# A change to a kernel

A Trainium2 kernel in raw Bass. Each change is traced through the code before it is run; then its result is given, and at the end why.

## The inputs

From the reference program:

~~~python
kernel_name = 'mk_early_fusion_d1_tok_img768_r4_90fc40'
~~~

The reference program's inputs, by name, type and shape:

~~~text
x: float32 [8, 96, 96, 3]
txt: float32 [8, 128, 192]
L0_tok_W_proj: float32 [768, 192]
L0_tok_b_proj: float32 [192]
L0_tok_cls_token: float32 [1, 1, 192]
L0_tok_pos_embedding: float32 [37, 192]
L0_attn_qkv_w: float32 [576, 192]
L0_attn_qkv_b: float32 [576]
L0_attn_out_w: float32 [192, 192]
L0_attn_out_b: float32 [192]
L0_ffn_weights_in: float32 [21, 192]
L0_ffn_weights_out: float32 [21, 192]
~~~

## The kernel

This version passes the check below. Parts that the changes do not touch are left out, as marked.

~~~python
from contextlib import ExitStack
import concourse.bass as bass
from concourse import mybir
ALU = mybir.AluOpType
ACT = mybir.ActivationFunctionType
F32 = mybir.dt.float32
BF16 = mybir.dt.bfloat16
F32R = mybir.dt.float32r
AX_X = mybir.AxisListType.X
B = 8
IMG = 37
TXT = 128
S = IMG + TXT
D = 192
H, HD = 12, 16
HALF, HH = D // 2, H // 2
KC = 6
STRIDE = 8
KT = (S + STRIDE - 1) // STRIDE
KI = (IMG + STRIDE - 1) // STRIDE
IB = 3
NODES = 21
EPS = 1e-5
SCALE = HD ** -0.5
DX = D + NODES
WX = 3 * D + NODES
SLOTS = 1 + TXT
TILES = ([("txt", b, 1) for b in range(0, 4)] + [("img", 0, 3), ("img", 3, 3), ("img", 6, 2)]
         + [("txt", b, 1) for b in range(4, 8)])
N = len(TILES)
PATCH_LOADS = [(0, 1), (1, 2), (2, 4), (4, 6)]
TEXTS = [n for n in range(N) if TILES[n][0] == "txt"]
IMAGES = [n for n in range(N) if TILES[n][0] == "img"]
TEXT_RUNS = [(0, 0, 4), (7, 4, 4)]
RUNS = [(0, 1, 2, 3), (4,), (5,), (6,), (7, 8, 9, 10)]
TURNS = [(0, 1), (2, 3), (4,), (5,), (6,), (7, 8), (9, 10)]
TAILS = [(0, 7), (7, 10), (10, 11)]
OUT_SETS = [[(0, 1), (2, 3), (4, 5), (6,)], [(7, 8), (9,)], [(10,)]]
ADDS = [(g, s) for g in range(len(TAILS)) for s in OUT_SETS[g]]
ROW_LEVEL5 = NODES
ROW_LEVEL6 = ROW_LEVEL5 + 11
ROW_REST = ROW_LEVEL6 + 5
ROWS = ROW_REST + 1
def rows(n):
    kind, _, count = TILES[n]
    return TXT if kind == "txt" else IMG * count
def keys(n):
    kind, _, count = TILES[n]
    return KT if kind == "txt" else KI * count
RANGES = ["x0", "x1", "im"]
PARTS = ["k0", "k1", "v0", "v1", "q0", "q1"]
def qkv(r, parts=PARTS):
    return [("qkv", r, p) for p in parts]
FRONT = (qkv("x0", ["k0", "k1"]) + [("turn", 2), ("turn", 3), ("turn", 4)] + qkv("x0", ["v0", "v1"])
         + qkv("im", ["k0", "k1", "v0", "v1"]) + [("turn", 5), ("turn", 6), ("means",)] + qkv("x0", ["q0", "q1"])
         + [("gain",)] + qkv("im", ["q0", "q1"]) + [("dots", 0)])
UNITS_AT = {
    0: qkv("x1", ["k0", "k1"]) + [("logits", 0, 4)],
    1: [("vbd", 0, 2), ("vbd", 2, 2)] + qkv("x1", ["q0"]),
    2: qkv("x1", ["q1"]) + [("logits", 4, 3)],
    3: qkv("x1", ["v0"]) + [("vbd", 4, 2), ("vbd", 6, 1)],
    4: qkv("x1", ["v1"]),
    5: [("logits", 7, 4)],
    6: [("vbd", 7, 2)],
    8: [("vbd", 9, 2)],
}
for step in range(N - 1):
    UNITS_AT.setdefault(step, []).append(("dots", step + 1))
UNITS = [u for u in FRONT if u[0] != "turn"] + [u for s in sorted(UNITS_AT) for u in UNITS_AT[s]]
PREPARE_AT = {2: [("qk", 0)], 3: [("qk", 1)], 5: [("spread", 4), ("spread", 5)], 6: [("spread", 6)],
              7: [("spread", 7)]}
LAG_VALUES, LAG_PROJECT = 1, 2
STEPS = N + LAG_PROJECT
VECTOR_READS = ("dots", "means")
RING = 2
def out_of_bank(unit):
    return sum(1 for u in UNITS[:UNITS.index(unit) + 1] if u[0] not in VECTOR_READS)
def vbd_unit(n):
    return [u for u in UNITS if u[0] == "vbd" and u[1] <= n < u[1] + u[2]][0]
def logits_unit(n):
    return [u for u in UNITS if u[0] == "logits" and u[1] <= n < u[1] + u[2]][0]
def range_of(n):
    kind, first, _ = TILES[n]
    return "im" if kind == "img" else "x0" if first < 4 else "x1"
def spreads(n):
    _, first, _ = TILES[n]
    return {"x0": 4 + first + 1, "im": 12, "x1": 12 + 2 * (first - 4 + 1)}[range_of(n)]
def normalised(n):
    return sum(1 if TILES[i][0] == "txt" else 2 for i in range(n + 1))
def build(nc, patch_in, emb_in, txt, wqkv, bqkv, wo, wo_rows_in, wout,
          ident_d, identb_d, mask_txt_d, mask_img_d, mask_end_d, head_cols_d,
          out):
    with ExitStack() as ctx:
        def sb(name, shape, dt=F32):
            return ctx.enter_context(nc.sbuf_tensor(name, shape, dt))
        def sem(name):
            return ctx.enter_context(nc.semaphore(name))
        ident = sb("ident", [128, 128])
        identb = sb("identb", [128, 128], BF16)
        mask_txt = sb("mask_txt", [TXT, H * (KT + 2)], BF16)
        mask_img = sb("mask_img", [IB * IMG, H * (IB * KI + 2)], BF16)
        mask_end = sb("mask_end", [rows(IMAGES[-1]), H * (keys(IMAGES[-1]) + 2)], BF16)
        head_cols = sb("head_cols", [HALF, HH])
        patch_sb = sb("patch_sb", [128, KC, B * IMG + D])
        emb_sb = sb("emb_sb", [IMG + 2, B * IMG + D])
        wqkv_sb = sb("wqkv_sb", [HALF, 2, WX])
        wqkv_hi = sb("wqkv_hi", [HALF, 2, WX], F32R)
        wqkv_lo = sb("wqkv_lo", [HALF, 2, WX], F32R)
        bqkv_sb = sb("bqkv_sb", [HALF, 6])
        wo_sb = sb("wo_sb", [HALF + 1, 2, DX])
        wo_rows = sb("wo_rows", [HALF, 2, 2, HALF + 1])
        win_centred = sb("win_centred", [HALF, 2, NODES])
        average = sb("average", [HALF, HALF])
        wout_sb = sb("wout_sb", [ROWS, D])
        h = sb("h", [128, N, DX])
        xn = sb("xn", [128, N, D])
        h2 = sb("h2", [128, N, DX])
        st1 = sb("st1", [128, N, 6])
        mv1 = sb("mv1", [128, N, 2])
        rs1 = sb("rs1", [128, N])
        dev1 = sb("dev1", [128, N])
        st2 = sb("st2", [128, N, 6])
        mv2 = sb("mv2", [128, N, 2])
        rs2 = sb("rs2", [128, N])
        expo = sb("expo", [128, N])
        xnT_x = [sb(f"xnT_x_{part}", [HALF, 2, B, TXT], F32R) for part in ("hi", "lo")]
        xnT_i = [sb(f"xnT_i_{part}", [HALF, 2, B * IMG], F32R) for part in ("hi", "lo")]
        lgT_x = sb("lgT_x", [HALF + NODES, B, TXT])
        lgT_i = sb("lgT_i", [HALF + NODES, B * IMG])
        q_x = sb("q_x", [HALF, 2, B, TXT])
        q_i = sb("q_i", [HALF, 2, B * IMG])
        kv_x = sb("kv_x", [HALF, 4, B, SLOTS])
        kv_i = sb("kv_i", [HALF, 4, 1 + B * IMG])
        qk_x = sb("qk_x", [HALF, 2, 2, B, TXT])
        qk_i = sb("qk_i", [HALF, 2, 2, B * IMG])
        spread_x = sb("spread_x", [HALF, B, 4, HH, KT])
        spread_i = sb("spread_i", [HALF, 4, B, HH, KI])
        vbd = sb("vbd", [HH * KT, N, 2, HALF])
        sc = sb("sc", [128, N, H * (KT + 2)])
        ps = sb("ps", [128, RING, 2, HH * KT])
        bandp = sb("bandp", [128, N, 2, H])
        pb = sb("pb", [128, RING, 2, D])
        mx = sb("mx", [128, N, H])
        sm = sb("sm", [128, N, H])
        rsm = sb("rsm", [128, N, H])
        pT = sb("pT", [HH * KT, RING, 2, 128])
        dots = sb("dots", [128, N, 2, H])
        bandv = sb("bandv", [HALF, RING, 2, 2, 128])
        oT = sb("oT", [HALF + 1, RING, 2, 128])
        gl = sb("gl", [128, N, NODES])
        on = sb("on", [128, N, NODES])
        co = sb("co", [128, N, ROWS])
        coT = sb("coT", [ROWS, N, 128])
        bank = [ctx.enter_context(nc.psum_tensor(f"bank{i}", [128, 512], F32)) for i in range(8)]
        R = bank[0:2]
        B_SC, B_BAND, B_PT, B_PV, B_PROJ, B_FF = bank[2:8]
        B_EMB = [B_PV, B_PROJ, B_FF]
        B_LN = [B_SC, B_BAND, B_PT]
        ld_ident, ld_masks, ld_heads, ld_emb = sem("ld_ident"), sem("ld_masks"), sem("ld_heads"), sem("ld_emb")
        ld_patch = [sem(f"ld_patch{i}") for i in range(len(PATCH_LOADS))]
        ld_txt = [sem(f"ld_txt{i}") for i in range(len(TEXT_RUNS))]
        ld_wqkv, ld_wo, ld_ff = sem("ld_wqkv"), sem("ld_wo"), sem("ld_ff")
        expo_set, pads_set, small_set, ones_set = sem("expo_set"), sem("pads_set"), sem("small_set"), sem("ones_set")
        emb_done, emb_out = sem("emb_done"), sem("emb_out")
        stats1, moments1, eps1, rstd1 = sem("stats1"), sem("moments1"), sem("eps1"), sem("rstd1")
        w_hi, w_lo = sem("w_hi"), sem("w_lo")
        xn_ready, xnT_psum = sem("xn_ready"), sem("xnT_psum")
        xnT_hi, xnT_lo = sem("xnT_hi"), sem("xnT_lo")
        unit_done = sem("unit_done")
        unit_out, befores_set = sem("unit_out"), sem("befores_set")
        dots_ready, dots_added = sem("dots_ready"), sem("dots_added")
# ... lines 172 to 184 left out
        def tokens(text, image, n):
            _, first, count = TILES[n]
            if TILES[n][0] == "txt":
                return text[:, first] if len(text.shape) == 3 else text[:, :, first]
            cols = slice(first * IMG, (first + count) * IMG)
            return image[:, cols] if len(image.shape) == 2 else image[:, :, cols]
        def turned_tokens(i, part):
            tiles = TURNS[i]
            n, b = tiles[0], B_LN[i % len(B_LN)][0:HALF, :]
            if len(tiles) == 2:
                first = TILES[n][1]
                return xnT_x[part][:, :, first:first + 2, :], b.rearrange("p (b g t) -> p g b t", b=2, g=2)
            return tokens(xnT_x[part], xnT_i[part], n), two(b, n)
        def strided(view, dims):
            return bass.AP(view.tensor, view.offset, [tuple(view.ap[0])] + [tuple(d) for d in dims])
        def values(n):
            _, first, _ = TILES[n]
            if TILES[n][0] == "txt":
                return strided(kv_x[:, 2, first, 0:1], [(1, 2), (B * SLOTS, 2), (1, TXT)])
            return strided(kv_i[:, 2, first * IMG:first * IMG + 1], [(1, 2), (1 + B * IMG, 2), (1, rows(n))])
        def scores(buf, n):
            k = keys(n) + 2
            return buf[0:rows(n), 0:H * k].rearrange("p (h k) -> p h k", h=H)
        def half_heads(view, half, lo, hi):
            return view[:, half * HH:(half + 1) * HH, lo:hi]
        def per_head(view, k):
            return view.unsqueeze(2).broadcast_to([view.shape[0], H, k])
        def two(view, n, cols=128):
            return view[:, 0:2 * cols].rearrange("p (g t) -> p g t", g=2)[:, :, 0:rows(n)]
        def ff_place(n):
            for tiles_of, banks in zip(OUT_SETS, ((B_SC, B_PT, B_BAND, R[0]), (B_PV, B_PROJ), (R[1],))):
                for b, tiles in zip(banks, tiles_of):
                    if n in tiles:
                        return b, D * tiles.index(n)
        def co_banks(g):
            return (R, R[1:2], [B_FF])[g]
        def qk_operands(r, half, w):
            if r == "im":
                return qk_i[:, w, half], q_i[:, half], kv_i[:, half, 1 - w:1 - w + B * IMG]
            b = 4 * RANGES.index(r)
            return (qk_x[:, w, half, b:b + 4], q_x[:, half, b:b + 4], kv_x[:, half, b:b + 4, 1 - w:1 - w + TXT])
        def turned(g):
            return sum((hi - lo + 3) // 4 for lo, hi in TAILS[:g + 1])
        block = ctx.enter_context(nc.Block())
        @block.sync
        def _(sp):
# ... lines 231 to 239 left out
            for i, (_, tiles) in enumerate(ADDS):
                sp.wait_ge(res_ready, i + 1)
                a, m = tiles[0], rows(tiles[0])
                sp.dma_start(out[0:m, a:a + len(tiles), :], h2[0:m, a:a + len(tiles), 0:D]).then_inc(stored, 16)
            sp.wait_ge(stored, 16 * len(ADDS))
        @block.gpsimd
        def _(pool):
# ... lines 247 to 254 left out
            def inverse_deviation(rs, raised, mv, tiles, eps_sem, rstd_sem, count):
                nc.gpsimd.tensor_scalar(raised[:, tiles], mv[:, tiles, 1], EPS, None, ALU.add).then_inc(eps_sem, 1)
                pool.wait_ge(eps_sem, count)
                nc.gpsimd.tensor_tensor(rs[:, tiles], raised[:, tiles], expo[:, tiles], ALU.pow).then_inc(rstd_sem, 1)
            for i, tiles in enumerate(RUNS):
                pool.wait_ge(moments1, tiles[-1] + 1)
                inverse_deviation(rs1, dev1, mv1, slice(tiles[0], tiles[-1] + 1), eps1, rstd1, i + 1)
            pool.wait_ge(rstd1, len(RUNS))
            nc.gpsimd.tensor_tensor(dev1[:, :], dev1[:, :], rs1[:, :], ALU.mult).then_inc(dev_ready, 1)
            def befores():
                pool.wait_ge(unit_out, out_of_bank(("qkv", "im", "v1")))
                nc.gpsimd.tensor_copy(kv_x[:, :, :, 0], kv_i[:, :, IMG::IMG]).then_inc(befores_set, 1)
            def products(r, half):
                pool.wait_ge(unit_out, out_of_bank(("qkv", r, f"q{half}")))
                for w in range(2):
                    o, q, k = qk_operands(r, half, w)
                    nc.gpsimd.tensor_tensor(o, q, k, ALU.mult).then_inc(qk_ready[r], 1)
            def head_mask(m):
                return head_cols[:, :].unsqueeze(1).unsqueeze(3).broadcast_to([HALF, 4, HH, m])
            def spread_images():
                for p in range(4):
                    nc.gpsimd.tensor_tensor(
                        spread_i[:, p],
                        strided(kv_i[:, p, 1:2], [(IMG, B), (0, HH), (STRIDE, KI)]),
                        head_cols[:, :].unsqueeze(1).unsqueeze(3).broadcast_to([HALF, B, HH, KI]),
                        ALU.mult).then_inc(spread_ready, 1)
            def spread_image_keys(b):
                nc.gpsimd.tensor_tensor(
                    spread_x[:, b, :, :, 0:KI],
                    strided(kv_i[:, 0, 1 + b * IMG:2 + b * IMG], [(1 + B * IMG, 4), (0, HH), (STRIDE, KI)]),
                    head_mask(KI), ALU.mult).then_inc(spread_ready, 1)
            def spread_text_keys(b):
                first_text = STRIDE * KI - IMG
                nc.gpsimd.tensor_tensor(
                    spread_x[:, b, :, :, KI:KT],
                    strided(kv_x[:, 0, b, 1 + first_text:2 + first_text],
                            [(B * SLOTS, 4), (0, HH), (STRIDE, KT - KI)]),
                    head_mask(KT - KI), ALU.mult).then_inc(spread_ready, 1)
# ... lines 293 to 309 left out
            def band_sum(n):
                pool.wait_ge(band_parts, n + 1)
                nc.gpsimd.tensor_tensor(bandv[:, n % RING, 1, :, 0:rows(n)], bandv[:, n % RING, 1, :, 0:rows(n)],
                                        bandv[:, n % RING, 0, :, 0:rows(n)], ALU.add).then_inc(band_ready, 1)
            pool.wait_ge(ld_heads, 16)
            pool.wait_ge(pads_set, 1)
            pool.wait_ge(unit_out, out_of_bank(("qkv", "x0", "v1")))
            for b in range(4):
                spread_text_keys(b)
# ... lines 319 to 322 left out
            for s in range(STEPS):
                if 0 <= s - LAG_VALUES < N:
                    band_sum(s - LAG_VALUES)
                if s < N:
                    normalise(s)
                for what, i in PREPARE_AT.get(s, []):
                    if what == "spread":
                        pool.wait_ge(unit_out, out_of_bank(("qkv", "x1", "v1")))
                        spread_text_keys(i)
                        spread_image_keys(i)
                    else:
                        if i == 0:
                            pool.wait_ge(befores_set, 1)
                        products("x1", i)
                for g, (lo, hi) in enumerate(TAILS):
                    if s == hi - 1 + LAG_PROJECT:
# ... lines 339 to 341 left out
        def _(act):
# ... lines 343 to 348 left out
            act.dma_start(mask_txt[:, :], mask_txt_d).then_inc(ld_masks, 16)
            act.dma_start(mask_img[:, :], mask_img_d).then_inc(ld_masks, 16)
            act.dma_start(mask_end[:, :], mask_end_d).then_inc(ld_masks, 16)
            def xnT_out(i):
                act.wait_ge(xnT_psum, i + 1)
                dst, src = turned_tokens(i, 0)
                nc.scalar.activation(dst, src, ACT.Copy).then_inc(xnT_hi, 1)
            def unit_evict(u):
                what = UNITS[u]
                act.wait_ge(unit_done, u + 1)
                if what[0] == "vbd":
                    _, n, count = what
                    k = HH * keys(n)
                    nc.scalar.activation(vbd[0:k, n:n + count, :, :].rearrange("p t g f -> p (t g f)"),
                                         R[u % 2][0:k, 0:count * D], ACT.Copy).then_inc(unit_out, 1)
                    return
                if what[0] == "gain":
                    nc.scalar.activation(wo_sb[:, :, D:DX], R[u % 2][0:HALF + 1, 0:2 * NODES]
                                         .rearrange("p (g n) -> p g n", g=2), ACT.Copy).then_inc(unit_out, 1)
                    return
                if what[0] == "logits":
                    _, n, count = what
                    act.wait_ge(dev_ready, 1)
                    for i in range(count):
                        m = rows(n + i)
                        last = nc.scalar.activation(h[0:m, n + i, D:DX], R[u % 2][0:m, i * NODES:(i + 1) * NODES],
                                                    ACT.Copy, scale=dev1[0:m, n + i:n + i + 1])
                    last.then_inc(unit_out, 1)
                    return
                _, r, p = what
                g = int(p[1])
                part = "qkv".index(p[0]) * 2 + g
                if r == "im":
                    dst = q_i[:, g] if p[0] == "q" else kv_i[:, part - 2, 1:]
                    src = R[u % 2][0:HALF, 0:B * IMG]
                else:
                    b = 4 * RANGES.index(r)
                    dst = q_x[:, g, b:b + 4] if p[0] == "q" else kv_x[:, part - 2, b:b + 4, 1:]
                    src = R[u % 2][0:HALF, :].rearrange("p (b t) -> p b t", b=4)
                if p == "v1":
                    rest = R[u % 2][HALF:HALF + NODES, :]
                    if r == "im":
                        nc.scalar.activation(lgT_i[HALF:, :], rest[:, 0:B * IMG], ACT.Copy)
                    else:
                        nc.scalar.activation(lgT_x[HALF:, b:b + 4, :].rearrange("p b t -> p (b t)"), rest, ACT.Copy)
                nc.scalar.activation(dst, src, ACT.Identity, bias=bqkv_sb[:, part:part + 1]).then_inc(unit_out, 1)
            def exponent(n):
                act.wait_ge(sc_shifted, n + 1)
                s = sc[0:rows(n), n, 0:H * (keys(n) + 2)]
                nc.scalar.activation(s, s, ACT.Exp, scale=SCALE).then_inc(sc_exp, 1)
            def repeat_band(n):
                m = rows(n)
                act.wait_ge(bandp_ready, n + 1)
                nc.scalar.activation(pb[0:m, n % RING].rearrange("p w (h f) -> p (w h) f", h=H),
                                     bandp[0:m, n].rearrange("p w h -> p (w h)").unsqueeze(2)
                                     .broadcast_to([m, 2 * H, HD]), ACT.Copy).then_inc(pb_ready, 1)
            def pT_out(n):
                k = HH * keys(n)
                act.wait_ge(p_psum, n + 1)
                nc.scalar.activation(pT[0:k, n % RING, :, 0:rows(n)], two(B_PT[0:k, :], n),
                                     ACT.Copy).then_inc(pT_ready, 1)
            def h2_out(n):
                m = rows(n)
                act.wait_ge(proj_psum, n + 1)
                if n == IMAGES[0]:
                    act.wait_ge(small_set, 4)
                nc.scalar.activation(h2[0:m, n, :], B_PROJ[0:m, 0:DX], ACT.Copy).then_inc(h2_ready, 1)
            def gelu(g):
                lo, hi = TAILS[g]
                act.wait_ge(h2_ready, hi)
                act.wait_ge(rstd2, g + 1)
                for n in range(lo, hi):
                    nc.scalar.activation(gl[:, n, :], h2[:, n, D:DX], ACT.Gelu,
                                         scale=rs2[:, n:n + 1]).then_inc(gelu_ready, 1)
            def coT_out(g):
                lo, hi = TAILS[g]
                for i, a in enumerate(range(lo, hi, 4)):
                    b = min(a + 4, hi)
                    act.wait_ge(coT_psum, (turned(g - 1) if g else 0) + i + 1)
                    nc.scalar.activation(coT[:, a:b, :].rearrange("p n t -> p (n t)"),
                                         co_banks(g)[i][0:ROWS, 0:(b - a) * 128], ACT.Copy).then_inc(coT_ready, 1)
            act.wait_ge(ld_wqkv, 32)
            nc.scalar.activation(wqkv_hi[:, :, :], wqkv_sb[:, :, :], ACT.Copy).then_inc(w_hi, 1)
            for i in range(2):
                xnT_out(i)
            for i, n in enumerate(IMAGES):
                act.wait_ge(emb_done, i + 1)
                nc.scalar.activation(h[0:rows(n), n, 0:D], B_EMB[i][0:rows(n), 0:D],
                                     ACT.Copy).then_inc(emb_out, 1)
            for u in FRONT:
                if u[0] == "turn":
                    xnT_out(u[1])
                elif u[0] not in VECTOR_READS:
                    unit_evict(UNITS.index(u))
            for s in range(STEPS):
                units = UNITS_AT.get(s, [])
                first = [u for u in units[:1] if u[0] not in VECTOR_READS]
                if s < N and first:
                    exponent(s)
                for u in first:
                    unit_evict(UNITS.index(u))
                if 0 <= s - LAG_VALUES < N:
                    pT_out(s - LAG_VALUES)
                if s < N and not first:
                    exponent(s)
                if 0 <= s - LAG_PROJECT < N:
                    h2_out(s - LAG_PROJECT)
                if s < N:
                    repeat_band(s)
                for u in units[1:]:
                    if u[0] not in VECTOR_READS:
                        unit_evict(UNITS.index(u))
                if s == N:
                    gelu(0)
                    gelu(1)
            coT_out(0)
            gelu(2)
            coT_out(1)
            coT_out(2)
        @block.vector
        def _(dve):
            def moments(src, st, mv, n, stats_sem, moments_sem, count):
                m = rows(n)
                nc.vector.bn_stats(st[0:m, n, :], src[0:m, n, 0:D]).then_inc(stats_sem, 1)
                dve.wait_ge(stats_sem, count)
                nc.vector.bn_aggr(mv[0:m, n, :], st[0:m, n, :]).then_inc(moments_sem, 1)
            def xn_out(n):
                m = rows(n)
                nc.vector.tensor_scalar(xn[0:m, n, :], h[0:m, n, 0:D], mv1[0:m, n, 0:1], rs1[0:m, n:n + 1],
                                        ALU.subtract, ALU.mult).then_inc(xn_ready, 1)
            nc.vector.memset(oT[HALF:HALF + 1, :, :, :], 1.0).then_inc(ones_set, 1)
            dve.wait_ge(small_set, 4)
            def moments_of_run(i):
                if i in (0, 4):
                    dve.wait_ge(ld_txt[i // 4], 16)
                else:
                    dve.wait_ge(emb_out, i)
                for n in RUNS[i]:
                    moments(h, st1, mv1, n, stats1, moments1, n + 1)
            def normalise_run(i):
                dve.wait_ge(rstd1, i + 1)
                for n in RUNS[i]:
                    xn_out(n)
            def xnT_rest(i):
                dve.wait_ge(xnT_hi, i + 1)
                dst, src = turned_tokens(i, 1)
                nc.vector.tensor_tensor(dst, src, turned_tokens(i, 0)[0], ALU.subtract).then_inc(xnT_lo, 1)
            moments_of_run(0)
            normalise_run(0)
            dve.wait_ge(ld_wqkv, 32)
            dve.wait_ge(w_hi, 1)
            nc.vector.tensor_tensor(wqkv_lo[:, :, :], wqkv_sb[:, :, :], wqkv_hi[:, :, :], ALU.subtract).then_inc(w_lo, 1)
            xnT_rest(0)
            xnT_rest(1)
            for i in range(1, 5):
                moments_of_run(i)
            for i in range(1, 5):
                normalise_run(i)
            for i in range(2, len(TURNS)):
                xnT_rest(i)
            u = UNITS.index(("means",))
            dve.wait_ge(unit_done, u + 1)
            nc.vector.tensor_tensor(win_centred[:, :, :], wqkv_sb[:, :, 3 * D:WX],
                                    R[u % 2][0:HALF, 0:NODES].unsqueeze(1).broadcast_to([HALF, 2, NODES]),
                                    ALU.subtract).then_inc(centred, 1)
            dve.wait_ge(pads_set, 1)
            for r in ("x0", "im"):
                for half in range(2):
                    dve.wait_ge(unit_out, out_of_bank(("qkv", r, f"q{half}")))
                    for w in range(2):
                        if w == 1:
                            dve.wait_ge(befores_set, 1)
                        o, q, k = qk_operands(r, half, w)
                        nc.vector.tensor_tensor(o, q, k, ALU.mult).then_inc(qk_ready[r], 1)
            def sum_dots(n):
                m = rows(n)
                u = UNITS.index(("dots", n))
                dve.wait_ge(unit_done, u + 1)
                nc.vector.tensor_reduce(dots[0:m, n].rearrange("p w h -> p (w h)"),
                                        R[u % 2][0:m, 0:2 * D].rearrange("p (g f) -> p g f", f=HD),
                                        AX_X, ALU.add).then_inc(dots_ready, 1)
            def add_dots(n):
                dve.wait_ge(sc_psum, n + 1)
                dve.wait_ge(dots_ready, n + 1)
                band = scores(B_SC[:, :], n)[:, :, keys(n):keys(n) + 2]
                nc.vector.tensor_tensor(band, band, dots[0:rows(n), n].rearrange("p w h -> p h w"),
                                        ALU.add).then_inc(dots_added, 1)
            def maxima(n):
                dve.wait_ge(dots_added, n + 1)
                nc.vector.tensor_reduce(mx[0:rows(n), n, :], scores(B_SC[:, :], n), AX_X, ALU.max).then_inc(max_ready, 1)
            def shift(n):
                dve.wait_ge(max_ready, n + 1)
                nc.vector.tensor_tensor(scores(sc[:, n, :], n), scores(B_SC[:, :], n),
                                        per_head(mx[0:rows(n), n, :], keys(n) + 2),
                                        ALU.subtract).then_inc(sc_shifted, 1)
            def sums(n):
                m = rows(n)
                dve.wait_ge(sc_exp, n + 1)
                nc.vector.tensor_reduce(sm[0:m, n, :], scores(sc[:, n, :], n), AX_X, ALU.add).then_inc(sum_ready, 1)
                dve.wait_ge(sum_ready, n + 1)
                nc.vector.reciprocal(rsm[0:m, n, :], sm[0:m, n, :]).then_inc(inv_ready, 1)
            def band_products(n):
                m = rows(n)
                dve.wait_ge(p_psum, n + 1)
                p = B_BAND[0:HALF, :].rearrange("p (w g t) -> p w g t", w=2, g=2)[:, :, :, 0:m]
                nc.vector.tensor_tensor(bandv[:, n % RING, :, :, 0:m], p, values(n), ALU.mult).then_inc(band_parts, 1)
            def attended(n):
                m = rows(n)
                dve.wait_ge(pv_psum, n + 1)
                dve.wait_ge(band_ready, n + 1)
                nc.vector.tensor_tensor(oT[0:HALF, n % RING, :, 0:m], two(B_PV[0:HALF, :], n),
                                        bandv[:, n % RING, 1, :, 0:m],
                                        ALU.add).then_inc(oT_ready, 1)
            def statistics_after(n):
                m = rows(n)
                dve.wait_ge(h2_ready, n + 1)
                nc.vector.bn_stats(st2[0:m, n, :], h2[0:m, n, 0:D]).then_inc(stats2, 1)
            def moments_after(n):
                m = rows(n)
                dve.wait_ge(stats2, n + 1)
                nc.vector.bn_aggr(mv2[0:m, n, :], st2[0:m, n, :]).then_inc(moments2, 1)
            ticks = [0]
            def tick(ins):
                ticks[0] += 1
                ins.then_inc(tree, 1)
                dve.wait_ge(tree, ticks[0])
            def path(g):
# ... lines 576 to 582 left out
                dve.wait_ge(tree, ticks[0])
                def children(first, count):
                    parents = on[:, lo:hi, first:first + count].unsqueeze(3).broadcast_to([128, k, count, 2])
                    o = on[:, lo:hi, 2 * first + 1:2 * (first + count) + 1].rearrange("p t (n s) -> p t n s", s=2)
                    tick(nc.vector.tensor_tensor(o, o, parents, ALU.mult))
                children(1, 2)
# ... lines 589 to 607 left out
            def results(adds):
                for i in adds:
                    _, tiles = ADDS[i]
                    a, k, m = tiles[0], len(tiles), rows(tiles[0])
                    b, c = ff_place(a)
                    dve.wait_ge(ff_psum, i + 1)
                    nc.vector.tensor_tensor(h2[0:m, a:a + k, 0:D], h2[0:m, a:a + k, 0:D],
                                            b[0:m, c:c + k * D].rearrange("p (t f) -> p t f", t=k),
                                            ALU.add).then_inc(res_ready, 1)
# ... lines 617 to 646 left out
            coefficients(2)
            results(range(2, len(ADDS)))
        @block.tensor
        def _(pe):
            def xn_transposes(i):
                if i >= len(B_LN):
                    pe.wait_ge(xnT_lo, i - len(B_LN) + 1)
                for j, n in enumerate(TURNS[i]):
                    m = rows(n)
                    pe.wait_ge(xn_ready, n + 1)
                    o = two(B_LN[i % len(B_LN)][0:HALF, 256 * j:256 * j + 256], n)
                    for half in range(2):
                        last = nc.tensor.transpose(o[:, half, :], xn[0:m, n, half * HALF:(half + 1) * HALF],
                                                   ident[0:m, 0:m])
                last.then_inc(xnT_psum, 1)
            def unit(u):
                what = UNITS[u]
                o = R[u % 2]
                if u >= 2 and UNITS[u - 2][0] == "means":
                    pe.wait_ge(centred, 1)
                elif u >= 2 and UNITS[u - 2][0] == "dots":
                    pe.wait_ge(dots_ready, UNITS[u - 2][1] + 1)
                elif u >= 2:
                    pe.wait_ge(unit_out, out_of_bank(UNITS[u - 2]))
                if what[0] == "qkv":
                    _, r, p = what
                    part = "qkv".index(p[0]) * 2 + int(p[1])
                    pe.wait_ge(xnT_lo, {"x0": 2, "im": 5, "x1": 7}[r])
                    cols = slice(part * HALF, (part + 1) * HALF)
                    if p == "v1":
                        cols = slice(part * HALF, WX)
                    dst = o[0:cols.stop - cols.start, 0:B * IMG] if r == "im" else o[0:cols.stop - cols.start, :]
                    products = [(half, w, x) for half in range(2)
                                for w, x in ((wqkv_hi, 0), (wqkv_hi, 1), (wqkv_lo, 0))]
                    for i, (half, w, x) in enumerate(products):
# ... lines 682 to 686 left out
                        last = nc.tensor.matmul(dst, w[:, half, cols], src,
                                                start=(i == 0), stop=(i == len(products) - 1))
                elif what[0] == "means":
                    pe.wait_ge(average_set, 1)
# ... lines 691 to 693 left out
                elif what[0] == "gain":
                    pe.wait_ge(centred, 1)
                    pe.wait_ge(ld_ff, 16)
                    for half in range(2):
                        for part in range(2):
                            last = nc.tensor.matmul(o[0:HALF + 1, half * NODES:(half + 1) * NODES],
                                                    wo_rows[:, part, half, :], win_centred[:, part, :],
                                                    start=(part == 0), stop=(part == 1))
                elif what[0] == "logits":
                    _, n, count = what
                    pe.wait_ge(unit_out, out_of_bank(("qkv", range_of(n), "v1")))
                    for i in range(count):
                        last = nc.tensor.transpose(o[0:rows(n + i), i * NODES:(i + 1) * NODES],
# ... lines 707 to 727 left out
            def block_diagonal(n, part):
                _, first, count = TILES[n]
                if TILES[n][0] == "txt":
                    return spread_x[:, first, part].rearrange("p h k -> p (h k)")
                return spread_i[:, part, first:first + count].rearrange("p b h k -> p (b h k)")
            def image_cols(i):
                _, first, _ = TILES[IMAGES[i]]
                return slice(first * IMG, first * IMG + rows(IMAGES[i]))
            pe.wait_ge(ld_emb, 16)
            for i, n in enumerate(IMAGES):
# ... lines 738 to 742 left out
                    for i in range(2):
                        xn_transposes(i)
                pe.wait_ge(ld_patch[load], 16)
                for k in range(a, b):
                    for i, n in enumerate(IMAGES):
                        last = nc.tensor.matmul(B_EMB[i][0:rows(n), 0:D], patch_sb[:, k, image_cols(i)],
                                                patch_sb[:, k, B * IMG:], start=False, stop=(k == KC - 1))
                        if k == KC - 1:
                            last.then_inc(emb_done, 1)
            pe.wait_ge(w_hi, 1)
            pe.wait_ge(w_lo, 1)
            for u in FRONT:
                if u[0] == "turn":
                    xn_transposes(u[1])
                else:
                    unit(UNITS.index(u))
            def make_scores(n):
                m, k = rows(n), keys(n)
                if n:
                    pe.wait_ge(sc_shifted, n)
                pe.wait_ge(unit_out, out_of_bank(("qkv", range_of(n), "q1")))
                pe.wait_ge(spread_ready, spreads(n))
                mask = mask_txt if TILES[n][0] == "txt" else mask_img
                if TILES[n][0] == "img" and TILES[n][2] != IB:
                    mask = mask_end
                o = scores(B_SC[:, :], n)
                nc.tensor.matmul(B_SC[0:m, 0:H * (k + 2)], identb[0:m, 0:m], mask[0:m, 0:H * (k + 2)],
                                 start=True, stop=False, skip_group_check=True)
                for half in range(2):
                    dst = half_heads(o, half, 0, k)
                    if TILES[n][0] == "img":
                        dst = dst.rearrange("p h (b k) -> p b h k", k=KI)
                    last = nc.tensor.matmul(dst, tokens(q_x[:, half], q_i[:, half], n), block_diagonal(n, half),
                                            start=False, stop=(half == 1), skip_group_check=True)
                last.then_inc(sc_psum, 1)
            def turn_probabilities(n):
                m, k = rows(n), keys(n)
                pe.wait_ge(p_ready, normalised(n))
                pe.wait_ge(pb_ready, n + 1)
                if n:
                    pe.wait_ge(pT_ready, n)
                    pe.wait_ge(band_parts, n)
                for half in range(2):
                    nc.tensor.transpose(two(B_PT[0:HH * k, :], n)[:, half, :], ps[0:m, n % RING, half, 0:HH * k],
                                        ident[0:m, 0:m])
                bnd = B_BAND[0:HALF, :].rearrange("p (w g t) -> p w g t", w=2, g=2)
                for w in range(2):
                    for half in range(2):
                        last = nc.tensor.transpose(bnd[:, 1 - w, half, 0:m],
                                                   pb[0:m, n % RING, w, half * HALF:(half + 1) * HALF], ident[0:m, 0:m])
                last.then_inc(p_psum, 1)
            def weigh_values(n):
                k = HH * keys(n)
                pe.wait_ge(pT_ready, n + 1)
                pe.wait_ge(unit_out, out_of_bank(vbd_unit(n)))
                if n:
                    pe.wait_ge(oT_ready, n)
                for half in range(2):
                    last = nc.tensor.matmul(two(B_PV[0:HALF, :], n)[:, half, :], vbd[0:k, n, half, :],
                                            pT[0:k, n % RING, half, 0:rows(n)], start=True, stop=True)
                last.then_inc(pv_psum, 1)
            def project(n):
                m = rows(n)
                if n:
                    pe.wait_ge(h2_ready, n)
                pe.wait_ge(unit_out, out_of_bank(logits_unit(n)))
                nc.tensor.matmul(B_PROJ[0:m, 0:DX], ident[0:m, 0:m], h[0:m, n, :], start=True, stop=False)
                pe.wait_ge(oT_ready, n + 1)
                for half in range(2):
                    kk = HALF + 1 if half == 0 else HALF
                    last = nc.tensor.matmul(B_PROJ[0:m, 0:DX], oT[0:kk, n % RING, half, 0:m], wo_sb[0:kk, half, :],
                                            start=False, stop=(half == 1))
                last.then_inc(proj_psum, 1)
            def turn_coefficients(g):
                lo, hi = TAILS[g]
                pe.wait_ge(co_ready, 4 * (g + 1))
                if g:
                    pe.wait_ge(coT_ready, turned(g - 1))
                for i, a in enumerate(range(lo, hi, 4)):
                    for n in range(a, min(a + 4, hi)):
                        last = nc.tensor.transpose(co_banks(g)[i][0:ROWS, (n - a) * 128:(n - a + 1) * 128],
                                                   co[:, n, :], ident[:, :])
                    last.then_inc(coT_psum, 1)
            def tree_output(g, sets):
                pe.wait_ge(coT_ready, turned(g))
                for tiles in sets:
                    for n in tiles:
                        b, c = ff_place(n)
                        last = nc.tensor.matmul(b[0:rows(n), c:c + D], coT[:, n, 0:rows(n)], wout_sb[:, :],
                                                start=True, stop=True)
                    last.then_inc(ff_psum, 1)
            pe.wait_ge(ld_masks, 64)
            for s in range(STEPS):
                if s < N:
                    make_scores(s)
                units = UNITS_AT.get(s, [])
                for u in units[:1]:
                    unit(UNITS.index(u))
                if 0 <= s - LAG_VALUES < N:
                    turn_probabilities(s - LAG_VALUES)
                if 0 <= s - LAG_PROJECT < N:
                    if s == LAG_PROJECT:
                        pe.wait_ge(ld_wo, 32)
                        pe.wait_ge(ones_set, 1)
                    project(s - LAG_PROJECT)
                if 0 <= s - LAG_VALUES < N:
                    weigh_values(s - LAG_VALUES)
                for u in units[1:]:
                    unit(UNITS.index(u))
            pe.wait_ge(pT_ready, N)
            pe.wait_ge(band_parts, N)
            turn_coefficients(0)
            tree_output(0, OUT_SETS[0][:2])
            turn_coefficients(1)
            tree_output(0, OUT_SETS[0][2:])
            turn_coefficients(2)
            pe.wait_ge(oT_ready, N)
            pe.wait_ge(h2_ready, N)
            tree_output(1, OUT_SETS[1])
            tree_output(2, OUT_SETS[2])
def _constants(np, bf16):
    masked = -1e30
    def score_mask(positions, key_positions):
        m = np.zeros((len(positions), H, len(key_positions) + 2), np.float32)
        for r, (b, i) in enumerate(positions):
            for c, (kb, j) in enumerate(key_positions):
                if kb != b or j > i:
                    m[r, :, c] = masked
            if i % STRIDE == 0:
                m[r, :, -2] = masked
            if i == 0 or (i - 1) % STRIDE == 0:
                m[r, :, -1] = masked
        return m.reshape(len(positions), -1).astype(bf16)
    def image(count):
        return ([(b, i) for b in range(count) for i in range(IMG)],
                [(b, STRIDE * j) for b in range(count) for j in range(KI)])
    return {
        "ident": np.eye(128, dtype=np.float32),
        "identb": np.eye(128).astype(bf16),
        "mask_txt": score_mask([(0, IMG + t) for t in range(TXT)], [(0, STRIDE * j) for j in range(KT)]),
        "mask_img": score_mask(*image(IB)),
        "mask_end": score_mask(*image(TILES[IMAGES[-1]][2])),
        "head_cols": np.kron(np.eye(HH), np.ones((HD, 1))).astype(np.float32),
    }
def kernel(x, txt, L0_tok_W_proj, L0_tok_b_proj, L0_tok_cls_token, L0_tok_pos_embedding,
           L0_attn_qkv_w, L0_attn_qkv_b, L0_attn_out_w, L0_attn_out_b,
           L0_ffn_weights_in, L0_ffn_weights_out):
    import ml_dtypes
    import numpy as np
    import concourse.bacc as bacc
    from concourse.bass_utils import run_bass_kernel_spmd
    side = x.shape[1] // 16
    patches = np.asarray(x).reshape(B, side, 16, side, 16, 3).transpose(2, 4, 5, 0, 1, 3).reshape(16 * 16 * 3, B, IMG - 1)
    xp = np.zeros((KC * 128, B, IMG), np.float32)
    xp[:, :, 1:] = patches
    emb_sel = np.zeros((IMG + 2, B, IMG), np.float32)
    emb_sel[0, :, 1:] = 1.0
    emb_sel[1, :, 0] = 1.0
    emb_sel[2:] = np.eye(IMG, dtype=np.float32)[:, None, :]
    wo = np.zeros((HALF + 1, 2, D), np.float32)
    wo[:HALF] = np.asarray(L0_attn_out_w).T.reshape(2, HALF, D).transpose(1, 0, 2)
    wo[HALF, 0] = np.asarray(L0_attn_out_b)
    emb_rows = np.concatenate([np.asarray(L0_tok_b_proj)[None], np.asarray(L0_tok_cls_token)[0],
                               np.asarray(L0_tok_pos_embedding)])
    arrays = {
        "patch": np.concatenate([xp.reshape(KC, 128, B * IMG), np.asarray(L0_tok_W_proj).reshape(KC, 128, D)],
                                axis=2).transpose(1, 0, 2),
        "emb": np.concatenate([emb_sel.reshape(IMG + 2, B * IMG), emb_rows], axis=1),
        "txt": np.asarray(txt).transpose(1, 0, 2),
        "wqkv": np.concatenate([np.asarray(L0_attn_qkv_w), np.asarray(L0_ffn_weights_in)]).T
        .reshape(2, HALF, WX).transpose(1, 0, 2),
        "bqkv": np.asarray(L0_attn_qkv_b).reshape(6, HALF).T,
        "wo": wo,
        "wo_rows": np.stack([np.concatenate([w.reshape(2, HALF, HALF), b.reshape(2, HALF, 1)], axis=2).transpose(1, 0, 2)
                             for w, b in ((np.asarray(L0_attn_out_w)[:, :HALF], np.asarray(L0_attn_out_b)),
                                          (np.asarray(L0_attn_out_w)[:, HALF:], np.zeros(D, np.float32)))], axis=2),
        "wout": np.concatenate([np.asarray(L0_ffn_weights_out)]
                               + [np.asarray(L0_ffn_weights_out)[-1:]] * (ROWS - NODES)),
        **_constants(np, ml_dtypes.bfloat16),
    }
    arrays = {f"in_{name}": np.ascontiguousarray(a) for name, a in arrays.items()}
    nc = bacc.Bacc("TRN2", target_bir_lowering=False, num_devices=1)
    aps = [nc.dram_tensor(name, a.shape, mybir.dt.from_np(a.dtype), kind="ExternalInput").ap()
           for name, a in arrays.items()]
    aps.append(nc.dram_tensor("out", (128, N, D), F32, kind="ExternalOutput").ap())
    build(nc, *aps)
    tiles = run_bass_kernel_spmd(nc, [arrays], core_ids=[0]).results[0]["out"]
    result = np.empty((B, S, D), np.float32)
    for n, (kind, first, count) in enumerate(TILES):
        if kind == "txt":
            result[first, IMG:] = tiles[:, n]
        else:
            result[first:first + count, :IMG] = tiles[:rows(n), n].reshape(count, IMG, D)
    return result
~~~

## The check

Each version is built for the chip and then run in the instruction-level simulator with its race detector on. The run must end, and the outputs must be finite and agree with the reference within bounds. A version can fail by a data race, a semaphore race, a deadlock, NaN or inf, wrong values, a read of memory that it has not written, or a refusal by the build. The simulator fills memory that was never written with NaN and refuses most reads of bytes that still belong to an earlier tile.

## Change 1, to the kernel above

~~~diff
--- before.py
+++ after.py
@@ -55,24 +55,25 @@
          + qkv("im", ["k0", "k1", "v0", "v1"]) + [("turn", 5), ("turn", 6), ("means",)] + qkv("x0", ["q0", "q1"])
          + [("gain",)] + qkv("im", ["q0", "q1"]) + [("dots", 0)])
 UNITS_AT = {
-    0: qkv("x1", ["k0", "k1"]) + [("logits", 0, 4)],
-    1: [("vbd", 0, 2), ("vbd", 2, 2)] + qkv("x1", ["q0"]),
-    2: qkv("x1", ["q1"]) + [("logits", 4, 3)],
-    3: qkv("x1", ["v0"]) + [("vbd", 4, 2), ("vbd", 6, 1)],
-    4: qkv("x1", ["v1"]),
+    0: qkv("x1", ["k0", "k1", "q0"]) + [("vbd", 0, 2), ("vbd", 2, 2)],
+    1: qkv("x1", ["q1"]) + [("logits", 0, 4)],
+    2: qkv("x1", ["v0"]) + [("logits", 4, 3)],
+    3: qkv("x1", ["v1"]) + [("vbd", 4, 2), ("vbd", 6, 1)],
     5: [("logits", 7, 4)],
-    6: [("vbd", 7, 2)],
-    8: [("vbd", 9, 2)],
+    7: [("vbd", 7, 2)],
+    9: [("vbd", 9, 2)],
 }
 for step in range(N - 1):
     UNITS_AT.setdefault(step, []).append(("dots", step + 1))
 UNITS = [u for u in FRONT if u[0] != "turn"] + [u for s in sorted(UNITS_AT) for u in UNITS_AT[s]]
-PREPARE_AT = {2: [("qk", 0)], 3: [("qk", 1)], 5: [("spread", 4), ("spread", 5)], 6: [("spread", 6)],
+PREPARE_AT = {1: [("qk", 0)], 2: [("qk", 1)], 4: [("spread", 4)], 5: [("spread", 5)], 6: [("spread", 6)],
               7: [("spread", 7)]}
 LAG_VALUES, LAG_PROJECT = 1, 2
 STEPS = N + LAG_PROJECT
 VECTOR_READS = ("dots", "means")
 RING = 2
+def leading(s):
+    return [u for u in UNITS_AT.get(s, [])[:1] if u[0] == "qkv"]
 def out_of_bank(unit):
     return sum(1 for u in UNITS[:UNITS.index(unit) + 1] if u[0] not in VECTOR_READS)
 def vbd_unit(n):
@@ -441,21 +442,19 @@
                 elif u[0] not in VECTOR_READS:
                     unit_evict(UNITS.index(u))
             for s in range(STEPS):
-                units = UNITS_AT.get(s, [])
-                first = [u for u in units[:1] if u[0] not in VECTOR_READS]
-                if s < N and first:
+                if s < N and leading(s):
                     exponent(s)
-                for u in first:
+                for u in leading(s):
                     unit_evict(UNITS.index(u))
                 if 0 <= s - LAG_VALUES < N:
                     pT_out(s - LAG_VALUES)
-                if s < N and not first:
+                if s < N and not leading(s):
                     exponent(s)
                 if 0 <= s - LAG_PROJECT < N:
                     h2_out(s - LAG_PROJECT)
                 if s < N:
                     repeat_band(s)
-                for u in units[1:]:
+                for u in UNITS_AT.get(s, [])[len(leading(s)):]:
                     if u[0] not in VECTOR_READS:
                         unit_evict(UNITS.index(u))
                 if s == N:
@@ -835,8 +834,7 @@
             for s in range(STEPS):
                 if s < N:
                     make_scores(s)
-                units = UNITS_AT.get(s, [])
-                for u in units[:1]:
+                for u in leading(s):
                     unit(UNITS.index(u))
                 if 0 <= s - LAG_VALUES < N:
                     turn_probabilities(s - LAG_VALUES)
@@ -847,7 +845,7 @@
                     project(s - LAG_PROJECT)
                 if 0 <= s - LAG_VALUES < N:
                     weigh_values(s - LAG_VALUES)
-                for u in units[1:]:
+                for u in UNITS_AT.get(s, [])[len(leading(s)):]:
                     unit(UNITS.index(u))
             pe.wait_ge(pT_ready, N)
             pe.wait_ge(band_parts, N)
~~~

### Trace

1. The hunks in order.
- `UNITS_AT`: new order of PE units. It touches bank parity `R[u % 2]`, `unit_done`, `unit_out`, `dots_ready`, and the writes of `kv_x`, `q_x`, `vbd`, `h`.
- `PREPARE_AT`: Pool runs `products("x1", …)` at steps 1 and 2, and the spreads one per step at 4 to 7. It touches `qk_x`, `spread_x`, `spread_ready`.
- `leading(s)`: the first unit of a step only if it is a `qkv`.
- Scalar loop: `exponent`, evictions and `pT_out` are ordered by `leading(s)`.
- Tensor loop, two hunks: only `leading(s)` precedes `turn_probabilities`. Everything else follows `weigh_values`.

2. Unit numbers. FRONT without turns has 15 units, 0 to 14, with `dots 0` = 14.
- Step 0: k0 15, k1 16, q0 17, vbd0 18, vbd2 19, dots1 20.
- Step 1: q1 21, logits0 22, dots2 23.
- Step 2: v0 24, logits4 25, dots3 26.
- Step 3: v1 27, vbd4 28, vbd6 29, dots4 30.
- Step 4: dots5 31. Step 5: logits7 32, dots6 33. Step 6: dots7 34.
- Step 7: vbd7 35, dots8 36. Step 8: dots9 37. Step 9: vbd9 38, dots10 39.

No unit was lost or doubled: x1 has k0, k1, q0, q1, v0, v1, and `vbd` covers tiles 0 to 10, as does `logits`.

3. Do PE and ACT walk the same order? PE runs `for u in leading(s)` and then `UNITS_AT.get(s, [])[len(leading(s)):]`. ACT runs the same two slices, skipping `VECTOR_READS`. `UNITS` concatenates whole steps. `out_of_bank` therefore still counts ACT's increments in ACT's order, and each `unit_out` value is met by one known eviction. Steps 10 to 12 give an empty list in both loops.

4. Step 0: can the longer list lock up? Unit 16 waits for `dots_ready` 1. Unit 17 waits for the output of 15, which ACT evicts after `exponent(0)`. That needs only `make_scores(0)` and dots 0, both already issued. Unit 18 waits for the output of 16, which ACT evicts after `repeat_band(0)`. That wait needs Pool `normalise(0)`, which needs `sums(0)` on Vector. Suspicion: dots1 now sits behind 18 and 19, so would Vector wait for `sum_dots(1)` before `sums(0)`? The vector loop is left out. In the old list dots1 was number 18 and waited for the output of k1 (16), which was also evicted after `repeat_band(0)`. The hidden order must therefore already place `sums(0)` before that wait, or the old version would have hung. The new chain 16, 18, 20 adds only ACT evictions after `repeat_band(0)`, and these need nothing from Vector. It closes.

5. Do the `vbd` units at step 0 find their spreads? They read `spread_x` for tiles 0 to 3, so they need `spreads(3)` = 8. The wait inside the unit is left out. The old list ran vbd(2,2) at step 1, where `make_scores(1)` guaranteed only 6, and vbd(4,2) at step 3, before `make_scores(4)` asked for 12. Those reads could be ordered by a wait in the unit itself. On Pool, counts up to 12 cannot come from `PREPARE_AT`, whose spreads are x1's alone, so they precede the loop. The visible text spreads and the image data there need `unit_out` of x0 v1 and im v1, both FRONT units. No circular wait appears.

6. Step 1. The PE order is `make_scores(1)`, 21, `turn_probabilities(0)`, `weigh_values(0)`, 22, 23. Unit 21 waits for the output of 19, evicted in ACT's step 0. ACT does `exponent(1)`, evicts 21, then runs `pT_out(0)`; PE passes from 21 to the turn without needing that eviction. `weigh_values(0)` waits for `vbd_unit(0)` = 18, which is complete by then. Unit 22 waits for `dots_ready` 2, which the scores of tile 1 need as well. Unit 23 waits for the output of 21. All are satisfiable.

7. Middle steps. Unit 24 waits for the output of 22, 25 for dots2, 26 for the output of 24, 27 for the output of 25, 28 for dots3, 29 for the output of 27, 30 for the output of 28, and 31 for the output of 29. Each awaited eviction is earlier in ACT's program or, like the output of 28 for 30, in the same tail slice after a unit already issued. Each awaited dots belongs to an earlier PE step.

8. Late steps. Unit 32 waits for dots4, 33 for dots5, 34 for the output of 32, 35 for dots6, 36 for dots7, 37 for the output of 35, 38 for dots8, and 39 for dots9. dots8 and dots10 formerly led steps 7 and 9, and now they follow `weigh_values`. Could Vector need them earlier? At old step 8, dots9 already sat after `weigh_values(7)`. A hidden loop that is uniform in s then accepts the late place. A special case in the unseen lines cannot be excluded, and this is the remaining doubt.

9. ACT order at steps 4 to 9. Without a leading unit, `pT_out(s-1)` precedes `exponent(s)`. `pT_out` needs `p_psum` s. PE's turn for that waits for `p_ready` of tile s-1, `pb_ready` s (ACT's previous step), `pT_ready` s-1 and `band_parts` s-1. None comes from `exponent(s)`, so there is no cycle. `repeat_band(s)` still follows `pT_out(s-1)`, whose `p_psum` wait covers the read of the same `pb` slot by tile s-2.

10. Consumers of moved producers. `project(0)` at step 2 needs logits0, at step 1. `project(4)` at step 6 needs logits4, at step 2. `project(7)` at step 9 needs logits7, at step 5. Unit 32 waits for x1 v1, unit 27. `weigh_values(4)` at step 5 needs 28, `weigh_values(7)` at step 8 needs 35, and `weigh_values(9)` at step 10 needs 38. Each producer is earlier on PE and each consumer carries its `unit_out` wait.

11. Pool. At step 1 `products("x1", 0)` waits for the output of 17, which also covers k0 (15). At step 2 half 1 waits for 21, covering k1 (16). `befores_set` is waited for at `i == 0`, for slot 0 of `kv_x`. At step 4 the spread waits for the output of 27, covering v0 (24) and both keys. ACT evicts 27 in step 3 after `exponent(3)`, which needs no Pool work of step 4. Increments stay in order 4, 5, 6, 7, so `spreads` values 14, 16, 18, 20 keep their meaning. Tile 7's scores come at step 7 and its spread at 4; tile 10's come at 10 and its spread at 7. Units 35 and 38 need 16 and 20, reached at Pool steps 5 and 7. `products` writes `qk_x` for b 4 to 7 only, first needed by dots7 at PE step 6.

12. Bank reuse at the tail. `turn_coefficients(0)` writes R[0] and R[1]. The last R[0] reader is now ACT's eviction of 38, covered by the `unit_out` wait of `weigh_values(9)`. The last R[1] reader is Vector's `sum_dots(10)`, covered through `dots_ready`, `sc_shifted` and the later `band_parts` N. The Trainium skill's PSUM page requires two engines on one bank and quadrant to be kept apart, and these waits do that. `vbd` is indexed by tile and written once per tile, so early writing overwrites nothing.

13. Weighing. No race, missing producer or cycle was found. The riskiest new access is PE's read of `spread_x` by vbd(2,2) at step 0, whose own wait is unseen. Its result is guarded by `pe.wait_ge(unit_out, out_of_bank(vbd_unit(n)))`. A hang through the unseen Vector order is the main residual risk. The forecast is a pass.

Verdict before the run: it passes the check (chance of passing: 88 in 100).

### Result

The version passed the check.

## Why change 1 passed

A near version deadlocked:

~~~text
DeadlockException: Deadlock detected!
simulate(): machine quiescent with 33 timeline(s) still parked — deadlock:
  core 0 I-1072: parked on SemWait { wait: SyncWait { sync_type: semaphore, id: 130, ant_name: Some("unit_out"), wait_mode: sem_ge_imm, wait_value: Some(19), wait_reg: None }, receive_overhead_ns: 29 }
  core 0 I-139: parked on SemWait { wait: SyncWait { sync_type: semaphore, id: 149, ant_name: Some("band_parts"), wait_mode: sem_ge_imm, wait_value: Some(2), wait_reg: None }, receive_overhead_ns: 35 }
[cut]
~~~

From that version to this one:

~~~diff
--- before.py
+++ after.py
@@ -56,6 +56,6 @@
          + [("gain",)] + qkv("im", ["q0", "q1"]) + [("dots", 0)])
 UNITS_AT = {
-    0: qkv("x1", ["k0", "k1", "q0"]) + [("logits", 0, 4)],
-    1: qkv("x1", ["q1"]) + [("vbd", 0, 2), ("vbd", 2, 2)],
+    0: qkv("x1", ["k0", "k1", "q0"]) + [("vbd", 0, 2), ("vbd", 2, 2)],
+    1: qkv("x1", ["q1"]) + [("logits", 0, 4)],
     2: qkv("x1", ["v0"]) + [("logits", 4, 3)],
     3: qkv("x1", ["v1"]) + [("vbd", 4, 2), ("vbd", 6, 1)],
~~~

The easiest break is `weigh_values(0)`, which PE runs at step 1. It waits at `pe.wait_ge(unit_out, out_of_bank(vbd_unit(n)))`, and the tail units of step 1 are issued only after it. The vbd of tile 0 must therefore be issued before it. The passing version lists `("vbd", 0, 2)` at step 0, as unit 18. FRONT gives 13 evictions, so k0, k1, q0 and this vbd give `unit_out` 14, 15, 16 and 17, and the wait is for 17.

The near version has `logits` at step 0 and both vbd units in step 1's tail. The counts there are logits 17, q1 18 and vbd(0,2) 19. PE would wait for 19 before issuing the unit that ACT must evict to reach 19. The message shows a park on `unit_out` 19, likely this wait. The park on `band_parts` 2 fits Pool's `band_sum(1)`: it needs `band_products(1)`, which needs PE's `turn_probabilities(1)` at step 2.

The old kernel also had this vbd at step 1, but `units[:1]` issued it before `weigh_values(0)`. `leading(s)` admits only `qkv`, so the vbd had to move a step earlier. The rule, from the code, is that PE cannot pass a wait whose producer comes later in its own program.

The trace in hindsight. The forecast was right. Step 6 decided it: `weigh_values(0)` waits for unit 18, issued at step 0. Step 10 does the same for the later tiles, with vbd units 28, 35 and 38 each issued before their consumer.



Steps 4, 5 and 8 rested partly on left-out lines: the Vector order, the wait inside the vbd unit and Pool's setup before its loop. The pass settles for the simulator that these do not hang or race; it says nothing about the chip. Step 13 named the `spread_x` read at step 0 as riskiest, while the near version shows that the tight place was the vbd's position relative to `weigh_values(0)`.

To carry over. When work units move between the slices before and after a consumer in a software-pipelined PE program, check for each consumer's semaphore wait that its producing unit is issued earlier on that same engine, above all for the first tile.
